# A change to a kernel

A Trainium2 kernel in Tile. Each change is traced through the code before it is run; then its result is given, and at the end why.

## The kernel

This version passes the check below. Parts that the changes do not touch are left out, as marked.

~~~python
from contextlib import ExitStack
import concourse.bass as bass
import concourse.tile as tile
from concourse import bass_isa, mybir
from concourse.masks import make_identity
from concourse._compat import with_exitstack
FP = mybir.dt.float32
FR = mybir.dt.float32r
AF = mybir.ActivationFunctionType
ALU = mybir.AluOpType
AX = mybir.AxisListType
PSUM = bass.MemoryType.PSUM
DRAM = bass.MemoryType.DRAM
P = 128
D = 512
NC = 4
T = 64
# ... lines 18 to 20 left out
G = 4
# ... lines 22 to 24 left out
SPLITS = [[0, 1, 2], [3, 4, 5]]
DIN = 1024
NCH = 8
NST = 16
HO = 1360
H8 = 170
NDN = 11
ISC = 128.0 ** -0.5
LAST_STAGE = 6
# ... lines 34 to 40 stand in the diff
        out += [2 * k, 2 * k + 1]
        if k == 5:
            out.append(12)
    return out
def rows_of(t):
    return TAIL if t == 12 else P
class Kernel:
    def __init__(self, ctx, tc, ins, out):
        self.ctx, self.tc, self.nc = ctx, tc, tc.nc
        self.i = ins
        self.out = out
        self.B = ins["x"].shape[0] // T
        self.n = 0
    def nm(self, s):
        self.n += 1
        return f"{s}_{self.n}"
    def sb(self, tag, shape, dt=FP, bufs=None, pool=None):
        if pool is None:
            pool, bufs = self.cp, bufs or self.bufs.get(tag)
        return pool.tile(shape, dt, name=self.nm(tag), tag=tag, bufs=bufs)
    def split(self, hi, lo, src, bias=None, eng=None):
        nc = self.nc
        eng = eng or nc.vector
        if bias is None:
            nc.scalar.copy(hi, src)
            eng.tensor_tensor(lo, src, hi.bitcast(FP), ALU.subtract)
# ... lines 67 to 84 stand in the diff
        nc.scalar.activation(out, out, AF.Exp, scale=-1.0)
        nc.vector.tensor_tensor(w, w, out, ALU.mult)
        nc.vector.scalar_tensor_tensor(out, w, 2.0, out, ALU.subtract, ALU.mult, reverse0=True)
    def layernorm(self, out, x, n, pool):
        nc = self.nc
        st = self.sb("ln_st", [P, 6], pool=pool)
        mv = self.sb("ln_mv", [P, 2], pool=pool)
# ... lines 92 to 98 stand in the diff
        c = self.ctx.enter_context(self.tc.tile_pool(name="const", bufs=1))
# ... lines 100 to 105 stand in the diff
            return t
        self.bq = ld("bq", [P, 32])
        self.bk = ld("bk", [P, NKV])
        self.bv = ld("bv", [P, NKV])
    def consts2(self):
        nc, i = self.nc, self.i
        c = self.c
        def ld(name, shape):
            t = c.tile(shape, FP, name="c_" + name)
            nc.sync.dma_start(out=t, in_=i[name])
            return t
        self.cw = ld("conv_w", [P, NCH, 4])
        self.cb = ld("conv_b", [P, NCH])
        self.bdt = ld("b_dt", [P, NCH])
        alog = ld("A_log", [P, NCH, NST])
        self.Dp = ld("Dp", [P, NCH])
        self.sgn_in = ld("sgn_in", [P, NC, 8])
        self.sgn_dn = ld("sgn_dn", [P, NDN, 8])
# ... lines 124 to 127 left out
        self.rmean = ld("rmean", [64, 1])
        self.A = c.tile([P, NCH, NST], FP, name="c_A")
        nc.scalar.activation(self.A, alog, AF.Exp)
        nc.vector.tensor_scalar(self.A, self.A, -1.0, None, ALU.mult)
    def scratch(self):
        d = self.ctx.enter_context(self.tc.tile_pool(name="scr", bufs=1, space=DRAM))
        self.d = d
        def t(name, shape):
            return d.tile(shape, FP, name="d_" + name)
# ... lines 137 to 140 left out
        self.wout_s = [t(f"wout{h}", [P, 2, D]) for h in range(NCH)]
        self.wat_s = [[t(f"wat{m}_{c}", [P, 2, D]) for c in range(NC)] for m in range(4)]
        self.ffn_s = [t(f"ffn{c}", [P, D]) for c in range(NC)]
        self.gu_s = [[t(f"gu{m}_{c}", [P, HO]) for c in range(NC)] for m in range(2)]
        self.dn_s = [t(f"dn{c}", [P, D]) for c in range(NDN)]
        self.bc_s = [t(f"bc{g}", [32, P]) for g in range(B // 2)]
    def q_ln(self, p):
# ... lines 148 to 150 left out
        self.qT = p.tile([P, 2, NC, NQ], FR, name="q_lnT", bufs=1)
        for g in range((NQ + P - 1) // P):
# ... lines 153 to 157 left out
            tp = self.acc()
# ... lines 159 to 162 left out
    def q_split(self, src, w):
# ... lines 164 to 166 left out
        h = self.sb("q_wh", [P, 2, NC, w], FR, pool=p, bufs=2)
        self.split(h[:, 0], h[:, 1], t)
        return h
    def q_head(self, kv):
        nc, i, p = self.nc, self.i, self.qp
        NQ = self.B * T
        nc.sync.dma_start(out=self.wk_s[kv], in_=self.q_split(i["Wk"][kv], P).bitcast(FP))
        for gh in range(2):
            wh = self.q_split(i["Wq"][kv, :, :, gh * 256 : (gh + 1) * 256], 256)
            qt = [self.sb("q_t", [P, self.B, 2, T], FR, pool=p, bufs=3) for _ in range(2)]
            for g in range(2):
                ps = self.acc()
                k = 0
                for c in range(NC):
                    for a, b in ((0, 0), (0, 1), (1, 0)):
                        nc.tensor.matmul(
                            ps[:, :NQ], lhsT=wh[:, a, c, g * P : (g + 1) * P], rhs=self.qT[:, b, c, :], start=k == 0, stop=k == 11
# ... lines 184 to 187 left out
                self.split(qt[0][:, :, g, :], qt[1][:, :, g, :], psv, bias=self.bq[:, h : h + 1])
                yield 2.6
            for hl in range(2):
                nc.sync.dma_start(
                    out=self.q_s[kv][:, :, hl, 2 * gh : 2 * gh + 2].rearrange("b p g t -> p b (g t)"),
                    in_=qt[hl].rearrange("p b g t -> p b (g t)").bitcast(FP),
                )
        if kv % 2 == 0:
            nc.sync.dma_start(out=self.wv_s[kv // 2], in_=self.q_split(i["Wv"][kv // 2], 256).bitcast(FP))
    def x_ctx(self, b, k):
        nc = self.nc
        o, w = BLK[k]
        if k == 5:
            t = self.sb("cxt", [P, 2, NC, 322], FR, pool=self.xp, bufs=1)
        else:
            t = self.sb("cxb", [P, 2, NC, 256], FR, pool=self.xp, bufs=5)
# ... lines 204 to 208 left out
    def x_v(self, b, j, ts):
        nc = self.nc
        if j not in self.wv_t:
            w = self.sb("wv", [P, 2, NC, 256], FR, pool=self.xp, bufs=1)
            nc.sync.dma_start(out=w.bitcast(FP), in_=self.wv_s[j])
            self.wv_t = {j: w}
        w = self.wv_t[j]
        for tp in ts:
            ps = self.px.tile([P, 2, 256], FP, name=self.nm("v_ps"), tag="kv", bufs=KVB)
# ... lines 218 to 232 left out
    def x_ks(self, b, i, s):
        nc = self.nc
        if s == 0:
            w = self.sb("wk", [P, 2, NC, P], FR, pool=self.xp, bufs=2)
            nc.sync.dma_start(out=w.bitcast(FP), in_=self.wk_s[i])
            q = self.sb("q", [P, 2, 256], FR, pool=self.xp, bufs=2)
            nc.sync.dma_start(out=q.bitcast(FP), in_=self.q_s[i][b].rearrange("p l g t -> p l (g t)"))
            self.wq[(b, i)] = (w, q)
        w, q = self.wq[(b, i)]
        ts = tiles_of(s)
        S = self.sb("S", [P, 7, 256], pool=self.xp, bufs=3)
        def kblock(blk):
            wd = BLK[blk][1]
            cx = self.ctxb[(b, blk)]
            ps = self.px.tile([P, D], FP, name=self.nm("k_ps"), tag="kv", bufs=KVB)
# ... lines 248 to 252 left out
            kt = self.sb("kt", [P, 2, 322], FR, pool=self.xp, bufs=2)
            self.split(kt[:, 0, :wd], kt[:, 1, :wd], ps[:, :wd], bias=self.bk[:, i : i + 1])
            return kt
        def sblock(blk, kt, n):
            for g in [(0, 1)] + ([(2,)] if blk == 5 else []):
                sp = self.px.tile([P, 2, 256], FP, name=self.nm("s_ps"), tag="kv", bufs=KVB)
                r = P
                for gi, u in enumerate(g):
                    r = rows_of(2 * blk + u)
                    for k, (a, m) in enumerate(((0, 0), (0, 1), (1, 0))):
                        nc.tensor.matmul(sp[:r, gi, :], lhsT=kt[:, a, u * P : u * P + r], rhs=q[:, m, :], start=k == 0, stop=k == 2)
# ... lines 264 to 273 left out
        nf = len([t for t in ts if t != 12])
        mx = self.sb("mx", [P, 256], pool=self.xp, bufs=1)
        nc.vector.tensor_reduce(mx, S[:, :nf, :].rearrange("p n q -> p q n"), AX.X, ALU.max)
        if nf < len(ts):
# ... lines 278 to 283 left out
        if s > 0:
            e = self.M[(b, i, s - 1)]
            nc.vector.tensor_tensor(e, e, M, ALU.subtract)
            nc.scalar.activation(e, e, AF.Exp, scale=ISC)
            self.e[(b, i, s)] = e
        for n0 in range(0, len(ts), 2):
            n1 = min(n0 + 2, len(ts))
            r = rows_of(ts[n1 - 1])
            m = n1 - n0
            sv = S[:r, n0:n1, :]
            nc.vector.tensor_tensor(sv, sv, M[:r, None, :].to_broadcast([r, m, 256]), ALU.subtract)
            nc.scalar.activation(sv, sv, AF.Exp, scale=ISC)
# ... lines 296 to 298 left out
        if nf < len(ts):
# ... lines 300 to 306 left out
    def x_av(self, b, i, s):
        nc = self.nc
        ts = tiles_of(s)
        po = self.px.tile([P, 256], FP, name=self.nm("o_ps"), tag="o", bufs=OB)
        j, hc = i // 2, (i % 2) * P
        S = self.pt[(b, i, s)]
        for n, t in enumerate(ts):
            r = rows_of(t)
            nc.tensor.matmul(po, lhsT=self.v[(b, j, t)][:r, hc : hc + P], rhs=S[:r, n], start=n == 0, stop=n == len(ts) - 1)
        yield 0.43 * len(ts)
        if s == 0:
            oa = self.sb("oA", [P, 256], pool=self.xp, bufs=2)
            nc.scalar.copy(oa, po)
            self.oa[(b, i)] = oa
        else:
# ... lines 322 to 328 left out
            ot = self.sb("ot", [P, 256], pool=self.xp, bufs=3)
            nc.scalar.activation(ot, oa, AF.Identity, bias=self.bv[:, i : i + 1])
            self.ot[(b, i)] = ot
            yield 0.01
    def x_wo(self, b, j):
        nc = self.nc
        q0, n = self.place[b]
        if j == 0 and q0 == 0:
            x = self.xw.tile([P, D], FP, name=self.nm("x1"), tag="x1")
            self.x1[b] = x
            nc.sync.dma_start(out=x[:n], in_=self.i["x"][b * T : b * T + n, :])
            bo = self.sb("wo", [P, D], pool=self.xp, bufs=WOB)
# ... lines 341 to 343 left out
        ps = self.acc()
        for h in range(2 * G):
            w = self.sb("wo", [P, D], pool=self.xp, bufs=WOB)
            nc.sync.dma_start(out=w, in_=self.i["Wo"][2 * j * G + h])
            ot = self.ot[(b, 2 * j + h // G)]
            r0 = (h % 2) * T
            nc.tensor.matmul(ps[r0 : r0 + T], lhsT=ot[:, (h % G) * T : (h % G + 1) * T], rhs=w, start=h < 2, stop=h >= 2 * G - 2)
            if h % 2:
                yield 0.85
        t = self.sb("wo", [P, D], pool=self.xp, bufs=WOB)[q0 : q0 + T]
# ... lines 354 to 358 left out
    def x_all(self, batches):
        self.wv_t, self.v, self.wq, self.M, self.e, self.ss, self.pt, self.oa, self.ctxb, self.ot, self.x1 = {}, {}, {}, {}, {}, {}, {}, {}, {}, {}, {}
# ... lines 361 to 374 left out
        def v(pr, ts):
            need(pr[0], 1 if ts[0][0] >= 6 else 0)
            for c in self.x_v(pr[0], pr[1], ts):
                yield c, None
        def q(kv):
            if kv < NKV:
                for _ in self.q_head(kv):
                    yield 0, None
        yield from q(0)
        yield from ks(units[0])
        yield from q(1)
        yield from v(pairs[0], [(0, 1), (2, 3), (4, 5)])
        wo = None
        for n, u in enumerate(units):
            if n + 1 < len(units):
                yield from ks(units[n + 1])
# ... lines 391 to 398 left out
            pr, ts = vwork[n]
            if pr is not None:
                yield from v(pr, ts)
            if n < 16 and n % 2 == 1:
                yield from q(n // 2 + 2)
            if u[1] % 2 == 1 and u[2] == 1:
                wo = (u[0], u[1] // 2)
        for c in self.x_wo(*wo):
            yield c, None
        yield 0, wo[0]
    def prep(self):
# ... lines 410 to 416 stand in the diff
            nc.sync.dma_start(out=dst, in_=t.bitcast(FP))
        for h in range(NCH):
            hilo(i["W_outT"][h], self.wout_s[h])
            yield 1.5
# ... lines 421 to 436 stand in the diff
            yield 3
        tot = self.sb("pf_tot", [P, 2])
        nc.vector.tensor_reduce(tot, acc, AX.X, ALU.add)
        al = self.sb("pf_all", [P, 2])
        nc.gpsimd.partition_all_reduce(al, tot, P, bass_isa.ReduceOp.add)
        self.s_ffn = self.c.tile([P, 1], FP, name="s_ffn")
        d = self.sb("pf_d", [P, 2])
        nc.vector.tensor_scalar(d[:, 0:1], al[:, 1:2], 1.0, None, ALU.max)
        nc.vector.reciprocal(d[:, 0:1], d[:, 0:1])
        nc.vector.tensor_tensor(d[:, 0:1], d[:, 0:1], al[:, 0:1], ALU.mult)
        nc.vector.tensor_scalar(d[:, 1:2], al[:, 1:2], 0.0, None, ALU.is_equal)
        nc.vector.tensor_tensor(self.s_ffn, d[:, 0:1], d[:, 1:2], ALU.add)
        yield 1
        for m in range(4):
            for c in range(NC):
                hilo(i["attnT"][m, c], self.wat_s[m][c])
                yield 1.5
        self.s_oct = []
# ... lines 455 to 461 stand in the diff
                if hf == 0:
                    nc.vector.tensor_copy(sums[:, m : m + 1], r[:, 0:1])
                else:
                    nc.vector.tensor_tensor(sums[:, m : m + 1], sums[:, m : m + 1], r[:, 1:2], ALU.add)
        self.oct = self.c.tile([P, 3], FP, name="s_oct")
        self.othr = self.c.tile([P, 2, 3], FP, name="s_othr")
        nc.gpsimd.partition_all_reduce(self.oct, sums[:, :3], P, bass_isa.ReduceOp.add)
        nc.vector.tensor_scalar(self.oct, self.oct, 1.0 / (8 * H8 * 64), None, ALU.mult)
        nc.vector.tensor_scalar(self.othr[:, 0], self.oct, 0.5, None, ALU.mult)
# ... lines 471 to 479 stand in the diff
            o = ko[1]
            nk = w // o
            nc.gpsimd.tensor_tensor(
                t[:, :w].rearrange("p (k o) -> p k o", o=o),
                pos[:, :w].rearrange("p (k o) -> p k o", o=o),
                sgn[:, :, None].to_broadcast([P, nk, o]),
                ALU.mult,
            )
            nc.sync.dma_start(out=dst, in_=t[:, :w].bitcast(FP))
        for m, name in enumerate(("gateM", "upM")):
            for c in range(NC):
                for k in range(0, 8, 2):
                    cs = slice(k * H8, (k + 2) * H8)
                    tern(m, i[name][c, :, cs], self.sgn_in[:, c, k : k + 2], self.gu_s[m][c][:, cs], 2 * H8, (2, H8))
                    yield 1.5
        for c in range(NDN):
            tern(2, i["downM"][c], self.sgn_dn[:, c, :], self.dn_s[c], D, (8, 64))
            yield 2
    def lnT(self, x, n, hl=True, tg="b2"):
        ln = self.sb(tg, [P, D])
        self.layernorm(ln, x, P, self.cp)
        return self.trT(ln, n, hl, tg)
    def trT(self, ln, n, hl=True, tg="b2"):
        nc = self.nc
        tp = self.acc().rearrange("p (c t) -> p c t", t=P)
        for c in range(NC):
            nc.tensor.transpose(tp[:, c, :], ln[:, c * P : (c + 1) * P], self.ident)
        if hl:
            r = self.sb("b4", [P, 2, NC, P], FR)
            self.split(r[:, 0], r[:, 1], tp)
            return lambda c, a: r[:, a, c, :]
        r = self.sb(tg, [P, NC, P], FP)
        nc.scalar.copy(r, tp)
        return lambda c, a: r[:, c, :]
    def acc(self):
        return self.pc.tile([P, D], FP, name=self.nm("acc"), tag="acc", bufs=self.accb)
    def silu(self, x, e, r):
        nc = self.nc
        nc.scalar.activation(e, x, AF.Exp, scale=-1.0)
# ... lines 519 to 539 stand in the diff
        r0 = bs[0] * T
        x = self.x1[bs[0]]
        def ffn(x, xo):
            ps = self.lin(self.lnT(x, n), self.ffn_s, exact=True)
            yield 6
            fb = self.sb("b2", [P, D])
            nc.sync.dma_start(out=fb, in_=i["ffn_b"])
            nc.gpsimd.tensor_tensor(fb, fb, x, ALU.add)
            nc.vector.scalar_tensor_tensor(xo, ps, self.s_ffn, fb, ALU.mult, ALU.add)
            yield 3
        blocks = [
            lambda x, xo: self.mamba(gi, x, xo),
            ffn,
            lambda x, xo: self.xattn1(bs, x, xo),
            self.attn1,
            self.ffn1,
        ]
        for f in blocks[: LAST_STAGE - 1]:
            xo = self.sb("xr", [P, D])
            yield from f(x, xo)
            x = xo
        nc.sync.dma_start(out=self.out[r0 : r0 + n, :], in_=x)
    def mamba(self, gi, x, xo):
        nc, i = self.nc, self.i
        tail = self.tail
        lt = self.lnT(x, P, hl=False, tg="a2")
        u = self.sb("lv", [P, NCH, 2, T])
        def proj(m):
            w = self.sb(self.tw, [P, NC, P])
            nc.sync.dma_start(out=w, in_=i["W_inT"][m])
            ps = self.acc()
            for k in range(NC):
                nc.tensor.matmul(ps[:, :P], lhsT=w[:, k, :], rhs=lt(k, 0), start=k == 0, stop=k == NC - 1)
            return ps[:, :P].rearrange("p (b t) -> p b t", t=T)
        def gate(c, z):
            nc.scalar.copy(z[:, c % 4], proj(NCH + c))
            if c % 4 == 3:
                self.silu(z, self.sb("a2", [P, 4, 2, T]), self.sb("a2", [P, 4, 2, T]))
        for c in range(NCH):
            psv = proj(c)
            xp = self.sb("xpad", [P, 2, T + 3])
# ... lines 581 to 583 left out
            nc.scalar.activation(uc, xp[:, :, 0:T], AF.Identity, bias=self.cb[:, c : c + 1], scale=self.cw[:, c, 0:1])
# ... lines 585 to 587 left out
            if c % 4 == 3:
                self.silu(u[:, c - 3 : c + 1], self.sb("a2", [P, 4, 2, T]), self.sb("a2", [P, 4, 2, T]))
                yield 4
        wx = self.sb(self.tw, [P, NCH, 64])
        nc.sync.dma_start(out=wx, in_=i["W_xT"])
        ps = self.acc()
        for c in range(NCH):
            nc.tensor.matmul(ps[:64, :P], lhsT=wx[:, c, :], rhs=u[:, c].rearrange("p b t -> p (b t)"), start=c == 0, stop=c == NCH - 1)
        sm = self.sb("sm", [64, P], bufs=1)
        nc.scalar.copy(sm, ps[:64, :P])
        sq = self.sb("a2", [64, P])
        nc.vector.tensor_tensor(sq, sm, sm, ALU.mult)
# ... lines 600 to 621 stand in the diff
                gate(c, z[:, c // 4 * 4 : c // 4 * 4 + 4])
                yield 1.5
        HS = self.hs
        nh = NST // HS
        dus = None if tail else self.sb("lv", [P, NCH, 2, T])
        def bcast(sh):
            bc = self.sb("bc", [P, 2, HS, 2, T])
            for a in range(2):
                r = a * NST + sh * HS
                nc.sync.dma_start(
                    out=bc[:, a].rearrange("p s b t -> p (s b t)"),
                    in_=self.bc_s[gi][r : r + HS].rearrange("r t -> (r t)")[None, :].to_broadcast([P, HS * P]),
# ... lines 634 to 640 stand in the diff
            nc.gpsimd.memset(da[:, :, :, 0:1], 0.0)
            du = self.sb("du", [P, 2, T]) if tail else dus[:, c]
            if tail or sh == 0:
                nc.gpsimd.tensor_tensor(du, dt[:, c], u[:, c], ALU.mult)
            h = self.sb(self.ts, [P, HS, 2, T])
            nc.gpsimd.tensor_tensor(h, bc[:, 0], du[:, None].to_broadcast([P, HS, 2, T]), ALU.mult)
            hf, df = h.rearrange("p s b t -> p (s b t)"), da.rearrange("p s b t -> p (s b t)")
            nc.vector.tensor_tensor_scan(hf, df, hf, 0.0, ALU.mult, ALU.add)
            (nc.gpsimd if c % 2 and not tail else nc.vector).tensor_tensor(h, h, bc[:, 1], ALU.mult)
            return h
        wps = None
        if tail:
            bcs = [bcast(sh) for sh in range(nh)]
            wps = self.acc()
            for c in range(NCH):
                yp = self.acc()
                for sh in range(nh):
                    h = scan(c, sh, bcs[sh])
                    for s in range(HS):
                        k = sh * HS + s
# ... lines 661 to 666 left out
        else:
            for sh in range(nh):
                bc = bcast(sh)
                for c in range(NCH):
                    h = scan(c, sh, bc)
# ... lines 672 to 675 left out
            wps = self.acc()
            for c in range(NCH):
                if c % 4 == 0:
                    z = self.sb("a2", [P, 4, 2, T])
                gate(c, z)
                yield 0.8
                if c % 4 == 3:
                    uc = u[:, c - 3 : c + 1]
                    nc.vector.tensor_tensor(uc, uc, z, ALU.mult)
                    for k in range(c - 3, c + 1):
                        self.mamba_out(k, u[:, k], wps)
                        yield 1
        nc.vector.tensor_tensor(xo, wps, x, ALU.add)
# ... lines 689 to 713 stand in the diff
        lt = self.lnT(x, P, hl=False)
        GW = [(0, 256), (0, 256), (1, 256), (1, 256), (2, 192), (2, 192), (2, 194)]
        SW = [512, 512, 577]
        TS = ((0, 4), (4, 8), (8, NT))
        def scores(k, b):
            q0 = k * T
            if self.tail:
                s = self.sb("bc", [T, LP])
                S = [s[:, :512], s[:, 512:1024], s[:, 1024:]]
            else:
                S = [self.sb("b2", [T, 512]), self.sb("b2", [T, 512]), self.sb("b2", [T, 578])]
            o = 0
            for m, w in GW:
                ps = self.acc()
                cx = self.sb(self.tc4, [P, NC, 256])
                nc.sync.dma_start(out=cx[:, :, :w], in_=i["ctxT"][b, :, :, o : o + w].rearrange("c p k -> p c k"))
                for c in range(2):
                    for half in range(2):
                        nc.tensor.matmul(
                            ps[half * T : half * T + T, :w], lhsT=lt(2 * half + c, 0)[:, q0 : q0 + T], rhs=cx[:, 2 * half + c, :w], start=c == 0, stop=c == 1
                        )
                lo = self.sb("b2", [T, 256])
# ... lines 736 to 745 left out
            for m in range(3):
                nc.scalar.activation(S[m][:, : SW[m]], S[m][:, : SW[m]], AF.Exp, bias=nm[:, 3:4], accum_out=sm2[:, m : m + 1])
            sm = sm2[:, 3:4]
            nc.vector.tensor_reduce(sm, sm2[:, 0:3], AX.X, ALU.add)
            nc.vector.reciprocal(sm, sm)
            yield 3
            return S, sm
        def values(k, b, S, sm):
            q0 = k * T
            pts = []
            for m, (t0, t1) in enumerate(TS):
                pt = self.sb("b2", [P, 5, T])
                tp = self.acc().rearrange("p (t q) -> p t q", q=T)
                for t in range(t0, t1):
                    r = rows_of(t)
                    nc.tensor.transpose(tp[:r, t - t0, :], S[m][:, (t - t0) * P : (t - t0) * P + r], self.ident[:T, :T])
                e = min(t1, 12) - t0
# ... lines 763 to 765 left out
                pts.append(pt)
                yield 2
            ps = self.acc()
            for t in range(NT):
                r = rows_of(t)
                cx = self.sb("w2", [P, D])
# ... lines 772 to 776 left out
            ta = self.sb("b2", [T, D])
            nc.scalar.copy(ta, ps[T:])
            nc.vector.tensor_tensor(ta, ps[:T], ta, ALU.add)
            if q0 == 0:
                nc.vector.scalar_tensor_tensor(xo[:T], ta, sm, x[:T], ALU.mult, ALU.add)
            else:
                tb = self.sb("b2", [P, D])
                nc.scalar.activation(tb[q0 : q0 + T], ta, AF.Copy, scale=sm)
                nc.vector.tensor_tensor(xo[q0 : q0 + T], tb[q0 : q0 + T], x[q0 : q0 + T], ALU.add)
            yield 2
        if self.tail:
            r = []
            for k, b in enumerate(bs):
                r.append((yield from scores(k, b)))
            for k, b in enumerate(bs):
                yield from values(k, b, *r[k])
        else:
            for k, b in enumerate(bs):
                S, sm = yield from scores(k, b)
                yield from values(k, b, S, sm)
    def attn1(self, x, xo):
        nc = self.nc
# ... lines 799 to 805 stand in the diff
            psv = ps.rearrange("p (d two) -> p d two", two=2)
            tv = t1.rearrange("p (d two) -> p d two", two=2)
            rv = r.rearrange("p (d two) -> p d two", two=2)
            nc.vector.scalar_tensor_tensor(rv[:, :, 0], psv[:, :, 1], self.rot[:, 1:2], tv[:, :, 0], ALU.mult, ALU.add)
            nc.vector.scalar_tensor_tensor(rv[:, :, 1], psv[:, :, 0], self.rot[:, 2:3], tv[:, :, 1], ALU.mult, ALU.add)
# ... lines 811 to 822 stand in the diff
            for k in range(2):
                nc.scalar.copy(
                    vb[h2 * T : (h2 + 1) * T, :, k, h2 * 16 : (h2 + 1) * 16],
                    ps[k * T : (k + 1) * T].rearrange("p (hp h2 d) -> p hp h2 d", h2=2, d=16)[:, :, h2, :],
                )
        yield 4
        o = self.sb("b2", [P, D])
        ov = o.rearrange("p (hp d) -> p hp d", d=32)
        def scores(c):
            sp = self.acc()
            for k in range(2):
                kb = self.sb(self.tk, [P, 8, T])
                nc.gpsimd.tensor_tensor(
                    kb, kT[:, c, k * T : (k + 1) * T][:, None, :].to_broadcast([P, 8, T]), self.hmask[:, :, None].to_broadcast([P, 8, T]), ALU.mult
                )
                nc.tensor.matmul(
                    sp[k * T : (k + 1) * T], lhsT=qT[:, c, k * T : (k + 1) * T], rhs=kb.rearrange("p h t -> p (h t)"), start=True, stop=True
                )
            s = self.sb("b2", [P, 8, T])
# ... lines 842 to 846 left out
            nc.vector.tensor_tensor(s, s, m[:, :, None].to_broadcast([P, 8, T]), ALU.subtract)
# ... lines 848 to 850 left out
            (nc.vector if self.tail else nc.gpsimd).tensor_tensor(s, s, m[:, :, None].to_broadcast([P, 8, T]), ALU.mult)
            return s
        def values(c, s):
            tp = self.acc().rearrange("p (k q) -> p k q", q=P)
# ... lines 855 to 857 left out
            pT = self.sb("b2", [P, NC, P])
            nc.scalar.copy(pT, tp)
            op = self.acc()
# ... lines 861 to 864 left out
                nc.scalar.copy(ov[k * T : (k + 1) * T, c * NC : (c + 1) * NC, :], opv[k * T : (k + 1) * T, :, k * 32 : (k + 1) * 32])
        ahead = self.ahead
        ss = []
        for c in range(NC + ahead):
            if c < NC:
                ss.append(scores(c))
                yield 4
            if c >= ahead:
# ... lines 873 to 886 stand in the diff
                t = self.sb("b2", [P, D])
# ... lines 888 to 893 stand in the diff
            nc.vector.tensor_tensor(h[:, :w], h[:, :w], gu[1][:, :w], ALU.mult)
            yield 3
            nk = (w + P - 1) // P
            if w % P:
                nc.gpsimd.memset(h[:, w : nk * P], 0.0)
            tp = self.acc().rearrange("p (c t) -> p c t", t=P)
            for c in range(nk):
                nc.tensor.transpose(tp[:, c, :], h[:, c * P : (c + 1) * P], self.ident)
            ht = self.sb("b4", [P, 2, NC, P], FR)
# ... lines 903 to 916 stand in the diff
        self.consts()
        self.scratch()
        self.xw = ctx.enter_context(tc.tile_pool(name="xw", bufs=2))
        self.xp = xctx.enter_context(tc.tile_pool(name="xp", bufs=2))
        qctx = ctx.enter_context(ExitStack())
        self.q_ln(qctx.enter_context(tc.tile_pool(name="qp", bufs=2, side="right")))
        B = self.B
        sizes = GROUPS.get(B) or [1] * B
        groups, k = [], 0
        for m in sizes:
            groups.append(list(range(k, k + m)))
            k += m
# ... lines 929 to 937 stand in the diff
                while c["got"] < goal:
                    try:
                        c["got"] += next(c["gen"])
                    except StopIteration:
                        if PRINT_COST:
# ... lines 943 to 948 stand in the diff
            advance(xdone / X_COST)
            if fin == 0:
                qctx.close()
                self.cp = ctx.enter_context(tc.tile_pool(name="cp", bufs=2, side="right"))
                start(self.prep(), xdone / X_COST, PREP_COST, PREP_END)
            if fin is not None and gi < len(groups) and groups[gi][-1] == fin:
                g = groups[gi]
# ... lines 956 to 977 stand in the diff
def _oct():
    import numpy as np
    triples = [(1, 2, 3), (1, 4, 5), (1, 7, 6), (2, 4, 6), (2, 5, 7), (3, 4, 7), (3, 6, 5)]
    J = np.zeros((8, 8), np.int64)
    S = np.zeros((8, 8), np.float32)
    def put(j, i, k, s):
        J[i, k], S[i, k] = j, s
    put(0, 0, 0, 1.0)
# ... lines 986 to 994 left out
def _layout(inp):
    import numpy as np
    f = np.float32
    B = inp["x"].shape[0]
# ... lines 999 to 1016 left out
    r["conv_w"] = inp["L0_attn_conv_w"].reshape(NCH, P, 4).transpose(1, 0, 2)
    r["conv_b"] = inp["L0_attn_conv_b"].reshape(NCH, P).T
    r["W_xT"] = inp["L0_attn_W_x"].reshape(64, NCH, P).transpose(2, 1, 0)
    r["W_dtT"] = inp["L0_attn_W_dt"].T
    r["b_dt"] = inp["L0_attn_b_dt"].reshape(NCH, P).T
    r["A_log"] = inp["L0_attn_A_log"].reshape(NCH, P, NST).transpose(1, 0, 2)
    r["Dp"] = inp["L0_attn_D"].reshape(NCH, P).T
    r["W_outT"] = inp["L0_attn_W_out"].T.reshape(NCH, P, D)
# ... lines 1025 to 1027 left out
    J, S = _oct()
# ... lines 1029 to 1033 left out
    dn = np.zeros((NDN * P, D), f)
    dn[:HO] = w
    r["downM"] = dn.reshape(NDN, P, D)
# ... lines 1037 to 1039 left out
    sd = np.zeros((NDN * P, 8), f)
    sd[:HO] = -S[np.arange(HO) // H8]
    r["sgn_dn"] = sd.reshape(NDN, P, 8).transpose(1, 0, 2)
# ... lines 1043 to 1049 left out
    r["rmean"] = (1.0 / np.array([32.0] * 32 + [16.0] * 32))[:, None].astype(f)
    return {k: np.ascontiguousarray(v) for k, v in r.items()}
def kernel(**inputs):
# ... lines 1053 to 1055 left out
    from concourse import mybir as _mybir
    from concourse.bass_utils import run_bass_kernel_spmd as _run
    nc = _bacc.Bacc("TRN2", target_bir_lowering=False, num_devices=1)
    arrays, ins = {}, {}
    for name, a in _layout({k: _np.asarray(v) for k, v in inputs.items()}).items():
        arrays[f"in_{name}_dram"] = a
        ins[name] = nc.dram_tensor(f"in_{name}_dram", a.shape, _mybir.dt.from_np(a.dtype), kind="ExternalInput").ap()
    B = inputs["x"].shape[0]
# ... lines 1064 to 1068 left out
~~~

## The check

Each version is built for the chip and then run in the instruction-level simulator with its race detector on. The run must end, and the outputs must be finite and agree with the reference within bounds. A version can fail by a data race, a semaphore race, a deadlock, NaN or inf, wrong values, a read of memory that it has not written, or a refusal by the build. The simulator fills memory that was never written with NaN and refuses most reads of bytes that still belong to an earlier tile. Tile gives a tile its slot at its first write; tiles of one tag take their slots in the order in which the code first writes them, while other ready work may be reordered; a deadlock over slots is found when the kernel is built.

## Change 1, to the kernel above

~~~diff
--- before.py
+++ after.py
@@ -34,7 +34,7 @@
 WOB = 4
 KVB, OB = 4, 1
 BUFS = {"a2": 4, "lv": 3, "bc": 1, "xpad": 1, "b2": 6, "b4": 3, "w2": 4, "xr": 3}
-BUFS_TAIL = {"a2": 6, "lv": 3, "du": 2, "bc": 2, "xpad": 4, "s4": 6, "kb": 2, "b2": 8, "b4": 3, "w2": 12, "xr": 3}
+BUFS_TAIL = {"a2": 6, "lv": 3, "du": 2, "bc": 2, "xpad": 4, "s4": 5, "da": 2, "kb": 2, "b2": 8, "b4": 3, "w2": 12, "xr": 3}
 def tiles_of(split):
     out = []
     for k in SPLITS[split]:
@@ -67,18 +67,21 @@
         else:
             nc.scalar.activation(hi, src, AF.Identity, bias=bias)
             eng.scalar_tensor_tensor(lo, src, bias, hi.bitcast(FP), ALU.add, ALU.subtract)
-    def rsqrt(self, out, v, eps, scale, n, pool, shape):
+    def rsqrt(self, out, v, eps, scale, pool, shape):
         nc = self.nc
         big = shape[1] > 1
+        w = self.sb("a2" if big else "rsq_w", shape, pool=None if big else pool)
         t = self.sb("a2" if big else "rsq_t", shape, pool=None if big else pool)
-        w = self.sb("a2" if big else "rsq_w", shape, pool=None if big else pool)
-        nc.vector.tensor_scalar(t, v, scale, eps, ALU.mult, ALU.add)
-        nc.scalar.activation(w, t, AF.Ln)
+        eps = eps[: shape[0]]
+        nc.scalar.activation(w, v, AF.Ln, bias=eps, scale=scale)
         nc.scalar.activation(w, w, AF.Exp, scale=-0.5)
-        nc.vector.tensor_tensor(t, t, w, ALU.mult)
-        nc.vector.tensor_tensor(t, t, w, ALU.mult)
-        nc.vector.tensor_scalar(t, t, -0.5, 1.5, ALU.mult, ALU.add)
-        nc.vector.tensor_tensor(out, w, t, ALU.mult)
+        if big:
+            nc.vector.tensor_scalar(t, v, scale, eps, ALU.mult, ALU.add)
+            nc.vector.tensor_tensor(t, t, w, ALU.mult)
+        else:
+            nc.vector.scalar_tensor_tensor(t, v, eps, w, ALU.add, ALU.mult)
+        nc.vector.scalar_tensor_tensor(t, t, -0.5, w, ALU.mult, ALU.mult)
+        nc.vector.scalar_tensor_tensor(out, t, 1.5, w, ALU.add, ALU.mult)
     def recip(self, out, w):
         nc = self.nc
         nc.scalar.activation(out, w, AF.Ln)
@@ -92,7 +95,7 @@
         rs = self.sb("ln_rs", [P, 1], pool=pool)
         nc.vector.bn_stats(st[:n], x)
         nc.vector.bn_aggr(mv[:n], st[:n])
-        self.rsqrt(rs[:n], mv[:n, 1:2], 1e-5, 1.0, n, pool, [n, 1])
+        self.rsqrt(rs[:n], mv[:n, 1:2], self.eps5, 1.0, pool, [n, 1])
         nc.vector.tensor_scalar(out, x, mv[:n, 0:1], rs[:n], ALU.subtract, ALU.mult)
     def consts(self):
         nc, i = self.nc, self.i
@@ -100,6 +103,10 @@
         self.c = c
         self.ident = c.tile([P, P], FP, name="ident")
         make_identity(nc, self.ident)
+        self.eps5 = c.tile([P, 1], FP, name="eps5")
+        nc.gpsimd.memset(self.eps5, 1e-5)
+        self.eps6 = c.tile([P, 1], FP, name="eps6")
+        nc.gpsimd.memset(self.eps6, 1e-6)
         def ld(name, shape):
             t = c.tile(shape, FP, name="c_" + name)
             nc.sync.dma_start(out=t, in_=i[name])
@@ -410,7 +417,7 @@
         nc, i = self.nc, self.i
         self.consts2()
         def hilo(src, dst):
-            w = self.sb("a2", [P, D])
+            w = self.sb("b2", [P, D])
             nc.sync.dma_start(out=w, in_=src)
             t = self.sb("b4", [P, 2, D], FR)
             self.split(t[:, 0], t[:, 1], w, eng=nc.gpsimd)
@@ -421,16 +428,16 @@
         acc = self.sb("pf_acc", [P, 2, NC])
         fw = []
         for c in range(NC):
-            w = self.sb("a2", [P, D])
+            w = self.sb("b2", [P, D])
             nc.sync.dma_start(out=w, in_=i["ffnT"][c])
-            pos = self.sb("a2", [P, D])
+            pos = self.sb("b2", [P, D])
             nc.vector.tensor_scalar(pos, w, 0.5, None, ALU.is_gt)
-            nt = self.sb("a2", [P, D])
+            nt = self.sb("b2", [P, D])
             nc.vector.scalar_tensor_tensor(nt, w, -0.5, pos, ALU.is_lt, ALU.subtract)
             t = self.sb("b4", [P, 2, D], FR)
             nc.scalar.activation(t[:, 0], nt, AF.Copy, scale=-1.0)
             nc.sync.dma_start(out=self.ffn_s[c], in_=t[:, 0].bitcast(FP))
-            m = self.sb("a2", [P, D])
+            m = self.sb("b2", [P, D])
             nc.vector.tensor_tensor(m, t[:, 0].bitcast(FP), w, ALU.mult)
             nc.vector.tensor_reduce(acc[:, 0, c : c + 1], m, AX.X, ALU.add)
             nc.vector.tensor_reduce(acc[:, 1, c : c + 1], nt, AX.X, ALU.add, apply_absolute_value=True)
@@ -455,7 +462,7 @@
         sums = self.sb("po_s", [P, 4])
         for m, name in enumerate(("w_gate", "w_up", "w_down")):
             for hf in range(2):
-                w = self.sb("a2", [P, D])
+                w = self.sb("b2", [P, D])
                 nc.sync.dma_start(out=w[:, :340], in_=i[name][:, hf * 340 : (hf + 1) * 340])
                 r = self.sb("po_r", [P, 2])
                 nc.vector.tensor_reduce(r[:, hf : hf + 1], w[:, :340], AX.X, ALU.add, apply_absolute_value=True)
@@ -471,9 +478,9 @@
         nc.vector.tensor_scalar(self.othr[:, 1], self.oct, -0.5, None, ALU.mult)
         yield 1
         def tern(m, src, sgn, dst, w, ko):
-            wt = self.sb("a2", [P, D])
+            wt = self.sb("b2", [P, D])
             nc.sync.dma_start(out=wt[:, :w], in_=src)
-            pos = self.sb("a2", [P, D])
+            pos = self.sb("b2", [P, D])
             nc.vector.tensor_scalar(pos[:, :w], wt[:, :w], self.othr[:, 0, m : m + 1], None, ALU.is_gt)
             nc.vector.scalar_tensor_tensor(pos[:, :w], wt[:, :w], self.othr[:, 1, m : m + 1], pos[:, :w], ALU.is_lt, ALU.subtract)
             t = self.sb("b2", [P, D], FR)
@@ -519,21 +526,28 @@
         nc.vector.tensor_scalar(e, e, 1.0, 1e38, ALU.add, ALU.min)
         self.recip(r, e)
         nc.vector.tensor_tensor(x, x, r, ALU.mult)
-    def lin(self, lt, wts, N=D, exact=False):
+    def lin(self, lt, wts, N=D, exact=False, tg="w2"):
         ps = self.acc()[:, :N]
         for c, w in enumerate(wts):
-            self.mm3(ps, lambda a: lt(c, a), w, N, c == 0, c == len(wts) - 1, exact)
+            self.mm3(ps, lambda a: lt(c, a), w, N, c == 0, c == len(wts) - 1, exact, tg)
         return ps
-    def mm3(self, ps, lhsT, wt, N, start, stop, exact=False):
-        nc = self.nc
-        w = self.sb("w2", [P, D], FR)
-        nc.sync.dma_start(out=w[:, :N].bitcast(FP), in_=wt if exact else wt[:, 0])
-        nc.tensor.matmul(ps, lhsT=lhsT(0), rhs=w[:, :N], start=start, stop=False)
-        nc.tensor.matmul(ps, lhsT=lhsT(1), rhs=w[:, :N], start=False, stop=stop and exact)
+    def mm3(self, ps, lhsT, wt, N, start, stop, exact=False, tg="w2"):
+        nc = self.nc
+        if exact:
+            wh = self.sb(tg, [P, D], FR)[:, :N]
+            nc.sync.dma_start(out=wh.bitcast(FP), in_=wt)
+        elif self.tail:
+            w = self.sb(tg, [P, 2, D], FR)
+            nc.sync.dma_start(out=w.bitcast(FP), in_=wt)
+            wh, wl = w[:, 0], w[:, 1]
+        else:
+            wh, wl = (self.sb(tg, [P, D], FR) for _ in range(2))
+            nc.sync.dma_start(out=wh.bitcast(FP), in_=wt[:, 0])
+            nc.sync.dma_start(out=wl.bitcast(FP), in_=wt[:, 1])
+        nc.tensor.matmul(ps, lhsT=lhsT(0), rhs=wh, start=start, stop=False)
         if not exact:
-            w = self.sb("w2", [P, D], FR)
-            nc.sync.dma_start(out=w[:, :N].bitcast(FP), in_=wt[:, 1])
-            nc.tensor.matmul(ps, lhsT=lhsT(0), rhs=w[:, :N], start=False, stop=stop)
+            nc.tensor.matmul(ps, lhsT=lhsT(0), rhs=wl, start=False, stop=False)
+        nc.tensor.matmul(ps, lhsT=lhsT(1), rhs=wh, start=False, stop=stop)
     def chain(self, gi, bs):
         nc, i = self.nc, self.i
         n = len(bs) * T
@@ -600,22 +614,24 @@
         ps2 = self.acc()
         nc.tensor.matmul(ps2[:64, :P], lhsT=self.rblk, rhs=sq, start=True, stop=True)
         rs = self.sb("a2", [64, P])
-        self.rsqrt(rs, ps2[:64, :P], 1e-6, self.rmean, 64, self.cp, [64, P])
+        self.rsqrt(rs, ps2[:64, :P], self.eps6, self.rmean, self.cp, [64, P])
         nc.vector.tensor_tensor(sm, sm, rs, ALU.mult)
         nc.sync.dma_start(out=self.bc_s[gi], in_=sm[32:64])
         yield 3
         dt = self.sb("lv", [P, NCH, 2, T])
-        for c in range(NCH):
-            if c % 4 == 0:
-                ps = self.acc()
-                wdt = self.sb(self.tw, [32, D])
-                nc.sync.dma_start(out=wdt, in_=i["W_dtT"][:, c * P : c * P + D])
-            cs = slice((c % 4) * P, (c % 4 + 1) * P)
-            nc.tensor.matmul(ps[:, cs], lhsT=wdt[:, cs], rhs=sm[:32], start=True, stop=True)
-            nc.scalar.activation(dt[:, c], ps[:, cs].rearrange("p (b t) -> p b t", t=T), AF.Identity, bias=self.bdt[:, c : c + 1])
-            if c % 4 == 3:
-                self.softplus(dt[:, c - 3 : c + 1], [P, 4, 2, T])
-                yield 4
+        for h in range(2):
+            ps = self.acc()
+            wdt = self.sb(self.tw, [32, D])
+            nc.sync.dma_start(out=wdt, in_=i["W_dtT"][:, h * D : (h + 1) * D])
+            for c in range(4):
+                cs = slice(c * P, (c + 1) * P)
+                nc.tensor.matmul(ps[:, cs], lhsT=wdt[:, cs], rhs=sm[:32], start=True, stop=True)
+            for c in range(4):
+                nc.scalar.activation(
+                    dt[:, 4 * h + c], ps[:, c * P : (c + 1) * P].rearrange("p (b t) -> p b t", t=T), AF.Identity, bias=self.bdt[:, 4 * h + c : 4 * h + c + 1]
+                )
+            self.softplus(dt[:, 4 * h : 4 * h + 4], [P, 4, 2, T])
+            yield 8
         if tail:
             z = self.sb("lv", [P, NCH, 2, T])
             for c in range(NCH):
@@ -634,7 +650,7 @@
                 )
             return bc
         def scan(c, sh, bc):
-            da = self.sb(self.ts, [P, HS, 2, T])
+            da = self.sb(self.td, [P, HS, 2, T])
             for s in range(HS):
                 k = sh * HS + s
                 nc.scalar.activation(da[:, s], dt[:, c], AF.Exp, scale=self.A[:, c, k : k + 1])
@@ -689,25 +705,26 @@
     def mamba_out(self, c, uc, ps):
         yt = self.sb("a2", [P, 2, P], FR)
         self.split(yt[:, 0, :], yt[:, 1, :], uc.rearrange("p b t -> p (b t)"))
-        self.mm3(ps, lambda a: yt[:, a, :], self.wout_s[c], D, c == 0, c == NCH - 1)
+        self.mm3(ps, lambda a: yt[:, a, :], self.wout_s[c], D, c == 0, c == NCH - 1, tg=self.t4)
     def softplus(self, x, shape):
         nc = self.nc
         z = self.sb("a2", shape)
         w = self.sb("a2", shape)
         l = self.sb("a2", shape)
+        q = self.sb("a2", shape) if self.tail else w
         nc.scalar.activation(z, x, AF.Abs)
         nc.scalar.activation(z, z, AF.Exp, scale=-1.0)
         nc.vector.tensor_scalar(w, z, 1.0, None, ALU.add)
         nc.scalar.activation(l, w, AF.Ln)
-        nc.vector.tensor_scalar(w, w, -1.0, None, ALU.add)
-        nc.vector.tensor_tensor(w, z, w, ALU.subtract)
-        nc.vector.tensor_tensor(l, l, w, ALU.add)
-        nc.vector.tensor_scalar(w, z, 1.0 / 3.0, -0.5, ALU.mult, ALU.add)
-        nc.vector.tensor_tensor(w, w, z, ALU.mult)
-        nc.vector.scalar_tensor_tensor(w, w, 1.0, z, ALU.add, ALU.mult)
-        nc.vector.tensor_tensor(w, w, l, ALU.subtract)
-        nc.vector.scalar_tensor_tensor(w, z, 2e-3, w, ALU.is_lt, ALU.mult)
-        nc.vector.tensor_tensor(l, l, w, ALU.add)
+        nc.vector.scalar_tensor_tensor(w, w, -1.0, z, ALU.add, ALU.subtract)
+        nc.vector.tensor_tensor(l, l, w, ALU.subtract)
+        nc.gpsimd.tensor_scalar(q, z, 1.0 / 3.0, -0.5, ALU.mult, ALU.add)
+        nc.gpsimd.tensor_tensor(q, q, z, ALU.mult)
+        nc.gpsimd.tensor_scalar(q, q, 1.0, None, ALU.add)
+        nc.gpsimd.tensor_tensor(q, q, z, ALU.mult)
+        nc.vector.tensor_tensor(q, q, l, ALU.subtract)
+        nc.vector.scalar_tensor_tensor(q, z, 2e-3, q, ALU.is_lt, ALU.mult)
+        nc.vector.tensor_tensor(l, l, q, ALU.add)
         nc.vector.scalar_tensor_tensor(x, x, 0.0, l, ALU.max, ALU.add)
     def xattn1(self, bs, x, xo):
         nc, i = self.nc, self.i
@@ -799,7 +816,7 @@
         lt = self.lnT(x, P)
         tr = []
         for m in range(2):
-            ps = self.lin(lt, self.wat_s[m])
+            ps = self.lin(lt, self.wat_s[m], tg=self.t4)
             t1 = self.sb("b2", [P, D])
             nc.scalar.activation(t1, ps, AF.Copy, scale=self.rot[:, 0:1])
             r = self.sb("b2", [P, D])
@@ -811,12 +828,12 @@
             tp = self.acc().rearrange("p (c t) -> p c t", t=P)
             for c in range(NC):
                 nc.tensor.transpose(tp[:, c, :], r[:, c * P : (c + 1) * P], self.ident)
-            t = self.sb("b2", [P, NC, P])
+            t = self.sb(self.tl, [P, NC, P])
             nc.scalar.copy(t, tp)
             tr.append(t)
             yield 4
         qT, kT = tr
-        ps = self.lin(lt, self.wat_s[2])
+        ps = self.lin(lt, self.wat_s[2], tg=self.t4)
         vb = self.sb("b4", [P, 16, 2, 32])
         nc.gpsimd.memset(vb, 0.0)
         for h2 in range(2):
@@ -873,14 +890,15 @@
                 values(c - ahead, ss[c - ahead])
                 yield 3
         ot = self.trT(o, P)
-        ps = self.lin(ot, self.wat_s[3])
+        ps = self.lin(ot, self.wat_s[3], tg=self.t4)
         nc.vector.tensor_tensor(xo, ps, x, ALU.add)
         yield 4
     def ffn1(self, x, xo):
         nc = self.nc
         lt = self.lnT(x, P)
         dn = self.acc()
-        for o, w in ((0, 512), (512, 512), (1024, 336)):
+        gus = {}
+        def lins(o, w):
             gu = []
             for m in range(2):
                 ps = self.lin(lt, [g[:, o : o + w] for g in self.gu_s[m]], N=w, exact=True)
@@ -888,6 +906,15 @@
                 nc.scalar.activation(t[:, :w], ps, AF.Copy, scale=self.oct[:, m : m + 1])
                 gu.append(t)
                 yield 2
+            gus[o] = gu
+        cols = ((0, 512), (512, 512), (1024, 336))
+        if self.tail:
+            for o, w in cols:
+                yield from lins(o, w)
+        for o, w in cols:
+            if not self.tail:
+                yield from lins(o, w)
+            gu = gus[o]
             e = self.sb("b2", [P, D])
             h = gu[0]
             self.silu(h[:, :w], e[:, :w], self.sb("b2", [P, D])[:, :w])
@@ -903,14 +930,15 @@
             self.split(ht[:, 0, :nk], ht[:, 1, :nk], tp[:, :nk])
             for c in range(nk):
                 cc = o // P + c
-                self.mm3(dn, lambda a: ht[:, a, c, :], self.dn_s[cc], D, cc == 0, cc == NDN - 1, exact=True)
+                self.mm3(dn, lambda a: ht[:, a, c, :], self.dn_s[cc], D, cc == 0, cc == NDN - 1, True, self.tn)
             yield 4
         nc.vector.scalar_tensor_tensor(xo, dn, self.oct[:, 2:3], x, ALU.mult, ALU.add)
+    def setup(self, **env):
+        self.__dict__.update(env)
     def run(self):
         nc, tc, ctx = self.nc, self.tc, self.ctx
         nc.scalar.preload_act_table_set("natural_log_exp_and_others")
-        self.bufs, self.accb, self.hs, self.tail, self.ahead = BUFS, 3, 4, False, 1
-        self.tw, self.ts, self.tc4, self.tk = "a2", "a2", "b4", "b2"
+        self.setup(bufs=BUFS, accb=3, hs=4, tail=False, ahead=1, **TAGS)
         self.pc = ctx.enter_context(tc.tile_pool(name="pc", bufs=2, space=PSUM))
         xctx = ctx.enter_context(ExitStack())
         self.px = xctx.enter_context(tc.tile_pool(name="px", bufs=2, space=PSUM))
@@ -929,9 +957,12 @@
         self.place = {b: (k * T, len(g) * T) for g in groups for k, b in enumerate(g)}
         side = []
         def start(gen, now, cost, end):
-            side.append({"gen": gen, "cost": cost, "got": 0.0, "t0": now, "end": end})
+            env = {k: getattr(self, k) for k in ENV}
+            side.append({"gen": gen, "cost": cost, "got": 0.0, "t0": now, "end": end, "env": env})
         def advance(now):
+            base = {k: getattr(self, k, None) for k in ENV}
             for c in list(side):
+                self.setup(**c["env"])
                 goal = c["cost"] * min(1.0, (now - c["t0"]) / max(c["end"] - c["t0"], 1e-9))
                 if now >= c["end"]:
                     goal = 1e9
@@ -943,6 +974,7 @@
                             print("side", c["got"])
                         side.remove(c)
                         break
+            self.setup(**base)
         gi, now, xdone = 0, 0.0, 0.0
         for cost, fin in self.x_all(list(range(B))):
             xdone += cost
@@ -956,22 +988,27 @@
                 now = xdone / X_COST
                 last = gi == len(groups) - 1
                 if last:
-                    advance(1e9)
                     xctx.close()
                     self.pc = ctx.enter_context(tc.tile_pool(name="pt", bufs=3, space=PSUM))
                     self.cp = ctx.enter_context(tc.tile_pool(name="tp", bufs=2))
-                    self.bufs, self.accb, self.hs, self.tail, self.ahead = BUFS_TAIL, 5, 8, True, 2
-                    self.tw, self.ts, self.tc4, self.tk = "w2", "s4", "s4", "kb"
-                start(self.chain(gi, g), now, CHAIN_COST[len(g)], now + SPAN[len(g)])
+                    self.setup(bufs=BUFS_TAIL, accb=5, hs=8, tail=True, ahead=2, **TAGS_TAIL)
+                start(self.chain(gi, g), now, CHAIN_COST, now + SPAN[gi])
+                if last:
+                    side.insert(0, side.pop())
                 gi += 1
-        advance(1e9)
+        while side:
+            now += 0.01
+            advance(now)
+TAGS = {"tw": "a2", "ts": "a2", "td": "a2", "tc4": "b4", "tk": "b2", "t4": "w2", "tl": "b2", "tn": "w2"}
+TAGS_TAIL = {"tw": "w2", "ts": "s4", "td": "da", "tc4": "s4", "tk": "kb", "t4": "s4", "tl": "lv", "tn": "a2"}
+ENV = ("cp", "pc", "bufs", "accb", "hs", "tail", "ahead", *TAGS)
 GROUPS = {8: [2, 2, 2, 2], 2: [2]}
-SPAN = {1: 1.6, 2: 2.6}
+SPAN = [3.0, 3.0, 3.0, 0.8]
 PREP_END = 2.2
 X_COST = 236.0
 PREP_COST = 120.0
-PRINT_COST = False
-CHAIN_COST = {1: 257.0, 2: 377.0}
+PRINT_COST = True
+CHAIN_COST = 377.0
 @with_exitstack
 def perceiver_kernel(ctx: ExitStack, tc: tile.TileContext, ins, out: bass.AP):
     Kernel(ctx, tc, ins, out).run()
~~~

### Trace

1. Hunks in diff order:
- `BUFS_TAIL`: `s4` 6 to 5, new `da` with 2 slots.
- `rsqrt`: `Ln` takes bias and scale, a new DVE chain follows, and `n` leaves the signature; `eps5` and `eps6` are new const tiles.
- `prep`: tag `a2` becomes `b2`.
- `lin`/`mm3`: tag argument; in the tail one [P,2,D] load; matmul order changes.
- dt loop: split into two halves of four.
- `scan`: `da` moves to `self.td`.
- `softplus`: part goes to GpSimd, with a fourth tile `q` in the tail.
- `attn1`: tags `t4` and `tl`.
- `ffn1`: all `lins` first in the tail; `tn` for down weights.
- `run`: environments per side generator, no `advance(1e9)` before the last chain, new `SPAN`, last chain placed first.

2. `rsqrt`, small case: w = (v+eps)^-0.5, t = (v+eps)w, then -0.5·t·w, then (t+1.5)·w. That is one Newton step. Big case: `tensor_scalar(t, v, scale, eps, ...)` takes two pointer scalars, both fp32 [64,1], and one PSUM tensor input, which the Trainium skill's VectorE page allows. `eps5` is memset in `consts()`, which runs before `q_ln`. Slots in `a2` with 4: `sq` ends at its matmul; w, then t, then `rs` are written. Three live tiles fit.

3. `mm3`. Non-exact: `start` on hi·wh, then hi·wl, then lo·wh with `stop`. Exact: wh with `start`, then lo·wh with `stop`. Every DMA precedes its reader. Non-tail needs 2 of 4 `w2`. In the tail, [P,2,D] is 4096 bytes, equal to an `s4` tile [P,8,2,64]. The generator unpack gives two tiles, both written by DMA. Closed.

4. dt halves: four matmuls each with `start=True` write columns 0-127 up to 384-511 of one bank, K=32. Does a later start damage an earlier column? The skill's PSUM page says that start clears bits and not data, and nothing accumulates here. Reads follow through Tile's dependencies. Slice `4 * h + c` covers 0..7; `W_dtT` columns 0-511 and 512-1023. Fine.

5. `softplus`: the old code forms l + (z-(w-1)); the new forms l - ((w-1)-z), the same value. q = (z/3-0.5)z, +1, ·z matches the old polynomial. Non-tail `q` is `w`, whose last use is the subtract before GpSimd rewrites it; Tile tracks that WAR. All operands of GpSimd are SBUF. Tail `a2`: z, w, l, q take 4 of 6.

6. Tail slots. Mamba `lv`: u, dt, z take 3 of 3; `attn1` then takes qT and kT after those are dead. `bc`: two `bcs`, 2 of 2. `s4`: h plus an output weight, of 5. `da` 2. `ffn1`: does holding six `gu` tiles starve `b2` with 8? `lnT`'s ln dies at the transposes. Six `gu`, `e` and silu's scratch make 8. Trip (0,512) then frees two `gu`, e and r; trip (512,512) takes two; trip (1024,336) the same. It fits exactly, with no ninth request before a release. Down weights go to `a2` with 6, otherwise idle.

7. PSUM: pc has 3 banks and px 4+1, total 8. After `xctx.close()` the `pt` pool takes 5 with `accb=5`, while older chains keep pc's 3 through their environment. Total 8.

8. Environments: `start` captures `cp`, `pc` and tags. For prep, `self.cp` is set just before. The first `advance` has no `cp`; `getattr(..., None)` covers it. `base` is restored before main code calls `self.acc()`. At the final loop `now` grows by 0.01 until every `end` passes, so goals become 1e9 and each generator ends.

9. Does the last chain read scratch before prep writes it? With groups [2,2,2,2], now is about 2, 4, 6, 8. Prep ends at 2.2, so it is complete at the last start. Chain 0 starts near 2, appended behind prep, and its scratch reads (`wout_s`, `ffn_s`) come late in its span to 5. With batch 2, the last group would start at about 2.0, ahead of 2.2, and the insert at index 0 would matter; the batch size is not printed. `SPAN` has four entries, which points to eight batches.

10. Overlap of chains in `cp`: chain 0 spans 2-5, chain 1 starts at 4. Chain 0 is at 251 of 377 by then, beyond mamba's `lv` use as far as printed yields show. `xr`: chain 0 holds two, chain 1's mamba output one: 3 of 3. `b4`: chain 0's lt and ht, at most one more. Prep's `b2` tiles: at most four live, none kept across a yield.

11. Space, now with `cp` and `tp` together. `cp`: a2 8192, lv 12288, bc 4096, xpad 544, b2 6×2336=14016, b4 12288, w2 8192, xr 6144, sm 512, small 1472: 67744. `tp`: a2 12288, lv 12288, du 1024, bc 16384, xpad 2176, s4 20480, da 8192, kb 4096, b2 16384, b4 12288, w2 24576, xr 6144, sm 512, small about 700: 137532. Const about 3200, xw 4096. Sum about 212500 against about 212800 (about 208 KiB). The change adds 4096 here. A few hundred bytes remain; some small tags stand in left-out lines, so this fits but narrowly.

12. Weighing: no fault follows on eight batches. The riskiest new access is the last chain's reads of prep's scratch once `advance(1e9)` is gone; `PREP_END = 2.2` against a start near 8 closes it. The residual risks are the narrow space sum and slot cycles between overlapping chains. The forecast is a pass.

Verdict before the run: it passes the check (chance of passing: 72 in 100).

### Result

The version passed the check.

## Why change 1 passed

A near version deadlocked:

~~~text
DeadlockException: Deadlock detected!
Tile x1_2464_14565 (needed by I-14566, InstDMACopy from kernel.py::346) is waiting for a slot of tag 'x1' of pool 'xw' (bufs=2); all of that tag's slots are held by x1_1352_8051, x1_241_1575.
Tile w2_1985_11949 (needed by I-11951, InstDMACopy from kernel.py::545) is waiting for a slot of tag 'w2' of pool 'cp' (bufs=4); all of that tag's slots are held by w2_1972_11896, w2_1973_11897, w2_1979_11923, w2_1980_11924.
Tile xpad_2320_13712 (needed by I-13713, InstMemset from kernel.py::595) is waiting for a slot of tag 'xpad' of pool 'cp' (bufs=1); all of that tag's slots are held by xpad_2296_13621.
[cut]
~~~

From that version to this one (the hunks that bear on the fault; 4 others are left out):

~~~diff
--- before.py
+++ after.py
@@ -712,15 +712,15 @@
         w = self.sb("a2", shape)
         l = self.sb("a2", shape)
-        q = self.sb("a2", shape)
+        q = self.sb("a2", shape) if self.tail else w
         nc.scalar.activation(z, x, AF.Abs)
         nc.scalar.activation(z, z, AF.Exp, scale=-1.0)
+        nc.vector.tensor_scalar(w, z, 1.0, None, ALU.add)
+        nc.scalar.activation(l, w, AF.Ln)
+        nc.vector.scalar_tensor_tensor(w, w, -1.0, z, ALU.add, ALU.subtract)
+        nc.vector.tensor_tensor(l, l, w, ALU.subtract)
         nc.gpsimd.tensor_scalar(q, z, 1.0 / 3.0, -0.5, ALU.mult, ALU.add)
         nc.gpsimd.tensor_tensor(q, q, z, ALU.mult)
         nc.gpsimd.tensor_scalar(q, q, 1.0, None, ALU.add)
         nc.gpsimd.tensor_tensor(q, q, z, ALU.mult)
-        nc.vector.tensor_scalar(w, z, 1.0, None, ALU.add)
-        nc.scalar.activation(l, w, AF.Ln)
-        nc.vector.scalar_tensor_tensor(w, w, -1.0, z, ALU.add, ALU.subtract)
-        nc.vector.tensor_tensor(l, l, w, ALU.subtract)
         nc.vector.tensor_tensor(q, q, l, ALU.subtract)
         nc.vector.scalar_tensor_tensor(q, z, 2e-3, q, ALU.is_lt, ALU.mult)
~~~

A tight place is the non-tail `softplus`, because `a2` has 4 slots there. `mamba` calls `self.lnT(x, P, hl=False, tg="a2")`. The transposed tile that `lt` reads is still needed by `gate`, which runs `proj(NCH + c)` only after the scans, so one slot stays taken.

`softplus` therefore has 3 slots. With `q = self.sb("a2", shape) if self.tail else w` it needs `z`, `w` and `l`: exactly 4 with `lt`. The GpSimd chain now stands after `nc.vector.tensor_tensor(l, l, w, ALU.subtract)`, the last read of the old `w`, so the alias also keeps the values right. In the tail, `a2` has 6 slots and needs 5.

The near version gave `q` its own tile and wrote it before `w` and `l`. `lt`, `z`, `q` and `w` fill the slots; `l` finds none, while `z`, `q` and `w` are freed only after `l` is used. The rule comes from the code and the message: a tile waits at its first write for a slot of its tag. The printed message names `x1`, `w2` and `xpad` waits and is cut before any `a2` line, so these are likely followers of that stall. The softplus edit alone was not run.

On a chip. No chip run of this version is shown, and a pass in the simulator leaves that open.

The trace in hindsight. The forecast was right, but the deciding `a2` count was never made: the non-tail `softplus` was not counted at all. Step 2 is false in "Three live tiles fit": the `lt` tile also lives in `a2`, so `w`, `t`, `rs` and `lt` make 4 of 4. Step 5 is false in "z, w, l, q take 4 of 6": the tail's `gate` calls follow `softplus`, so `lt` makes it 5 of 6. Step 5 did test the reuse of `w` correctly. Step 9's start times "about 2, 4, 6, 8" and the batch count were estimates, and step 11 left small tags open; the pass settles that the pools fit and no slot cycle exists in this build.

To carry over. When a helper gains a scratch tile in a shared tag, count its simultaneous tiles plus every caller tile of that tag that is still used later, by the caller itself or by a later closure, against each mode's slot count. When a tile is aliased to save a slot, check that its old value's last read comes first.
